# A change to a kernel

A Trainium2 kernel in Tile. Each change is traced through the code before it is run; then its result is given, and at the end why.

## The inputs

The reference program's inputs, by name, type and shape:

~~~text
L0_attn_x: float32 [1, 2048, 512]
L0_attn_w_qkv: float32 [1536, 512]
L0_attn_b_qkv: float32 [1536]
L0_attn_w_out: float32 [512, 512]
L0_attn_b_out: float32 [512]
L0_ffn_gate_W_packed: int32 [4096, 256]
L0_ffn_gate_scales: float32 [4096, 16]
L0_ffn_up_W_packed: int32 [4096, 256]
L0_ffn_up_scales: float32 [4096, 16]
L0_ffn_down_W_packed: int32 [512, 2048]
L0_ffn_down_scales: float32 [512, 128]
~~~

## The kernel

This version passes the check below. Lines that stand in the diff are not repeated here, as marked.

~~~python
# ... lines 1 to 6 stand in the diff
from concourse.masks import make_identity
from concourse._compat import with_exitstack
F32 = mybir.dt.float32
F32R = mybir.dt.float32r
F16 = mybir.dt.float16
U32 = mybir.dt.uint32
I32 = mybir.dt.int32
AF = mybir.ActivationFunctionType
ALU = mybir.AluOpType
AX = mybir.AxisListType
P = 128
S = 2048
D = 512
H = 16
HD = 32
NT = S // P
NB = S // 512
NC = 16
NQ = 4
EPS = 1e-5
# ... lines 27 to 36 stand in the diff
    PSUM = bass.MemoryType.PSUM
    def pool(stack, name, bufs=1, **kw):
        return stack.enter_context(tc.tile_pool(name=name, bufs=bufs, reuse_waits="tile", **kw))
    const = pool(ctx, "const")
    res = pool(ctx, "res")
    small = pool(ctx, "small", 2)
# ... lines 43 to 112 stand in the diff
                nc.vector.tensor_scalar(sgn, w, 12, 0x8000, ALU.logical_shift_left, ALU.bitwise_and)
                nc.vector.scalar_tensor_tensor(sgn, w, 24, sgn, ALU.logical_shift_left, ALU.bitwise_or)
                f16 = mag.bitcast(F16)
                v16 = val.rearrange("p n b -> p (n b)")
# ... lines 117 to 129 stand in the diff
                gu = psb.tile([P, 2, 512], F32, tag="b", name=f"gu_{nm}")
                xh, xl = xT[tb]
                for j, wt in enumerate((wg, wu)):
                    for k in range(4):
                        cols = slice((k // 2) * 256 + b * P, (k // 2) * 256 + (b + 1) * P)
                        mm3(
                            gu[:, j, :], wt[:, 0, k % 2, cols], wt[:, 1, k % 2, cols], xh[:, k, :], xl[:, k, :],
                            k == 0, k == 3,
                        )
                t1 = ap.tile([P, 512], F32, tag="t1", name=f"t1_{nm}")
                nc.scalar.activation(t1, gu[:, 0, :], AF.Square)
                nc.vector.scalar_tensor_tensor(t1, t1, 1.0 / GELU_B, gu[:, 0, :], ALU.add, ALU.mult)
                nc.scalar.activation(t1, t1, AF.Tanh, scale=GELU_A * GELU_B)
                t2 = ap.tile([P, 512], F32, tag="t2", name=f"t2_{nm}")
                nc.vector.scalar_tensor_tensor(t2, t1, 1.0, gu[:, 0, :], ALU.add, ALU.mult)
                nc.vector.tensor_tensor(t2, t2, gu[:, 1, :], ALU.mult)
                ih = ap.tile([P, 512], F32R, tag="ih", name=f"ih_{nm}")
                il = ap.tile([P, 512], F32R, tag="il", name=f"il_{nm}")
                nc.scalar.copy(ih, t2)
                nc.vector.tensor_tensor(il, t2, ih.bitcast(F32), ALU.subtract)
                return ih, il
            pos = {}
            def down(c, tb, b, wd, ih, il):
                for i in range(4):
                    t = 4 * tb + i
                    if b == 0:
                        pos[i] = bank(i, [P, 512], f"po_{phase}_{c}_{t}")
                    po = pos[i]
                    cols = bass.ts(i, P)
                    mm3(po, ih[:, cols], il[:, cols], wd[:, 0, b, :], wd[:, 1, b, :], b == 0, b == 1)
                    if b == 1:
# ... lines 161 to 187 stand in the diff
        with ExitStack() as st:
            qkp = pool(st, "qk")
# ... lines 190 to 205 stand in the diff
            nc.sync.dma_start(out=bv_sb, in_=bv.partition_broadcast(P))
            bo_sb = an.tile([P, D], F32, tag="avs", name="bo_sb")
            nc.sync.dma_start(out=bo_sb, in_=bo.partition_broadcast(P))
            def split(src, hi, lo):
# ... lines 210 to 220 stand in the diff
                    f = half_row(f"wv_{i}", F32).rearrange("p (k n) -> p k n", k=2)
# ... lines 222 to 259 stand in the diff
                nc.gpsimd.memset(m, 0.0)
                nc.gpsimd.affine_select(
                    out=m, in_=m, compare_op=ALU.is_ge, fill=MASKED, base=0, pattern=[[step, P]],
                    channel_multiplier=-step,
                )
                mr = qkp.tile([P, P], F32R, tag=f"mask_{nm}", name=f"maskr_{nm}")
# ... lines 266 to 350 stand in the diff
                    split(wf, w[:, 0], w[:, 1])
                    wo_of[j] = w
                w = wo_of[j]
                yield
# ... lines 355 to 416 stand in the diff
                if parts[0][0] == 0:
                    avs_of[0] = bank(2, [3 * HD, 512], f"av_{h}_{g}")
                av = avs_of[0]
                for n, (c, w, o) in enumerate(parts):
                    for b in range(2):
                        nc.tensor.matmul(
                            av[:, 512 - w :], lhsT=v[:, c, :], rhs=ph[:, b, o : o + w],
                            start=(c == 0 and b == 0), stop=(c == 4 * g + 3 and b == 1),
                        )
                if c == 4 * g + 3:
                    finish_block(h, g, av)
            def late():
# ... lines 429 to 468 stand in the diff
    L0_attn_b_qkv,
    L0_attn_w_out,
    L0_attn_b_out,
    L0_ffn_gate_W_packed,
    L0_ffn_gate_scales,
    L0_ffn_up_W_packed,
    L0_ffn_up_scales,
    L0_ffn_down_W_packed,
    L0_ffn_down_scales,
):
    import numpy as np
    import concourse.bacc as bacc
    from concourse.bass_utils import run_bass_kernel_spmd
    def rows(w):
        return np.asarray(w).reshape(NC, P, 2, 2, -1)
    def code_chunks(w):
        return rows(w).transpose(0, 4, 3, 2, 1).reshape(NC, P, 1, 512)
    def scale_chunks(s):
        return rows(s).transpose(0, 4, 3, 2, 1).reshape(NC, 8, 1, 512)
    down_codes = np.asarray(L0_ffn_down_W_packed).T.reshape(NC, P, 1, D)
    down_scales = np.asarray(L0_ffn_down_scales).T.reshape(NC, 8, 1, D)
    wqkv, bqkv = np.asarray(L0_attn_w_qkv), np.asarray(L0_attn_b_qkv)
    layout = {
        "x": np.asarray(L0_attn_x).reshape(S, D),
        "codes": np.concatenate(
            [code_chunks(L0_ffn_gate_W_packed), code_chunks(L0_ffn_up_W_packed), down_codes], axis=2
        ),
        "scales": np.concatenate(
            [scale_chunks(L0_ffn_gate_scales), scale_chunks(L0_ffn_up_scales), down_scales], axis=2
        ),
        "wqk": wqkv[: 2 * D].reshape(2, NQ, P, 2, P, 2).transpose(1, 4, 3, 5, 0, 2).reshape(NQ, P, 4, 2 * P),
        "bqk": bqkv[: 2 * D].reshape(2, NQ, P).transpose(2, 1, 0),
        "wv": wqkv[2 * D :].reshape(D, 2, P, 2).transpose(2, 1, 3, 0).reshape(P, 4, D),
        "bv": bqkv[2 * D :],
        "wo": np.asarray(L0_attn_w_out).T.reshape(NQ, P, D),
        "bo": np.asarray(L0_attn_b_out),
    }
    nc = bacc.Bacc("TRN2", target_bir_lowering=False, num_devices=1)
    arrays, t = {}, {}
    for name, a in layout.items():
        a = np.ascontiguousarray(a)
        arrays[f"in_{name}"] = a
        t[name] = nc.dram_tensor(f"in_{name}", a.shape, mybir.dt.from_np(a.dtype), kind="ExternalInput").ap()
    out = nc.dram_tensor("out_0", (S, D), F32, kind="ExternalOutput").ap()
    with tile.TileContext(nc, schedule_with_timeline_sim=True) as tc:
        macaron_kernel(
            tc, t["x"], t["codes"], t["scales"], t["wqk"], t["bqk"], t["wv"], t["bv"], t["wo"], t["bo"], out,
        )
    r = run_bass_kernel_spmd(nc, [arrays], core_ids=[0])
    return r.results[0]["out_0"].reshape(1, S, D)
~~~

## The check

Each version is built for the chip and then run in the instruction-level simulator with its race detector on. The run must end, and the outputs must be finite and agree with the reference within bounds. A version can fail by a data race, a semaphore race, a deadlock, NaN or inf, wrong values, a read of memory that it has not written, or a refusal by the build. The simulator fills memory that was never written with NaN and refuses most reads of bytes that still belong to an earlier tile. Tile gives a tile its slot at its first write; tiles of one tag take their slots in the order in which the code first writes them, while other ready work may be reordered; a deadlock over slots is found when the kernel is built.

## Change 1, to the kernel above

~~~diff
--- before.py
+++ after.py
@@ -1,6 +1,5 @@
-import itertools
 import math
-from contextlib import ExitStack
+from contextlib import ExitStack, nullcontext
 import concourse.bass as bass
 import concourse.tile as tile
 from concourse import mybir
@@ -27,10 +26,21 @@
 MASKED = -1e30
 GELU_A = 0.7978845608028654
 GELU_B = 0.044715
+OUTS = 1200
+SPRI = 0
+RPRI = 0
 PF_BUFS = 4
-LAG = 3
-HI = "AAAD"
-LO = "PDPP"
+LAG = 5
+SLACK_NS = 1000000
+TWICE = 0
+LATE0 = 2
+XN = 2
+NVEC = (0,)
+POOL_LO = 2
+LATE1 = 3000
+LATE_AT = 2000
+LOS = "DDDD"
+LEAD = 0
 @with_exitstack
 def macaron_kernel(ctx: ExitStack, tc: tile.TileContext, x, codes, scales, wqk, bqk, wv, bv, wo, bo, out):
     nc = tc.nc
@@ -43,70 +53,96 @@
     psb = pool(ctx, "psb", 2, space=PSUM)
     psm = pool(ctx, "psm", space=PSUM)
     def bank(i, shape, name):
-        tag = ("m", "m", "av", "misc")[i]
-        return psm.tile(shape, F32, tag=tag, name=name, bufs=2 if i < 2 else 1)
+        tag = "av" if i == 2 else "m"
+        return psm.tile(shape, F32, tag=tag, name=name, bufs=1 if i == 2 else 3)
     big = pool(ctx, "big")
     def xt_tile(tb, part, name):
-        tag = "ph" if part == 0 or tb == 0 else ("o", "low", "rb")[tb - 1]
-        return big.tile([P, 4, 512], F32R, tag=tag, name=name, bufs=5 if tag == "ph" else 1)
+        return big.tile([P, 4, 512], F32R, tag="ph", name=name, bufs=8)
+    def spare(name, dtype):
+        return big.tile([P, 2, 1024], dtype, tag="ex", name=name, bufs=2)
     xs = []
-    for t in range(NT):
-        xt = res.tile([P, D], F32, tag=f"x{t}", name=f"x{t}")
-        nc.sync.dma_start(out=xt, in_=x[t * P : (t + 1) * P, :])
-        xs.append(xt)
+    def load_x(n):
+        for t in range(len(xs), n):
+            xt = res.tile([P, D], F32, tag=f"x{t}", name=f"x{t}")
+            nc.sync.dma_start(out=xt, in_=x[t * P : (t + 1) * P, :])
+            xs.append(xt)
+    load_x(2)
     ident = const.tile([P, P], F32, tag="ident", name="ident")
     make_identity(nc, ident)
     ident_r = const.tile([P, P], F32R, tag="ident_r", name="ident_r")
     nc.vector.tensor_copy(ident_r, ident)
     eps = const.tile([P, 1], F32, tag="eps", name="eps")
     nc.gpsimd.memset(eps, EPS)
+    warm = const.tile([P, 1], F32, tag="warm", name="warm")
+    nc.scalar.activation(warm, eps, AF.Sqrt)
     def mm3(ps, lh, ll, rh, rl, first, last):
         nc.tensor.matmul(ps, lhsT=lh, rhs=rh, start=first, stop=False)
         nc.tensor.matmul(ps, lhsT=lh, rhs=rl, start=False, stop=False)
         nc.tensor.matmul(ps, lhsT=ll, rhs=rh, start=False, stop=last)
-    def norm_transposed(phase, tb):
+    def norm_transposed(phase, tb, row_tile, spread=False, early=False):
         nm = f"{phase}_{tb}"
         mv = small.tile([P, 4, 2], F32, tag="mv", name=f"mv_{nm}")
+        rstd = small.tile([P, 4], F32, tag="rstd", name=f"rstd_{nm}")
+        def root(i, n):
+            nc.scalar.activation(rstd[:, i : i + n], mv[:, i : i + n, 1], AF.Sqrt, bias=eps)
+            nc.vector.reciprocal(rstd[:, i : i + n], rstd[:, i : i + n])
         for i in range(4):
             st = small.tile([P, 6], F32, tag="st", name=f"st_{nm}_{i}")
             nc.vector.bn_stats(out=st, in_=xs[4 * tb + i])
-            nc.vector.bn_aggr(out=mv[:, i, :], in_=st)
-        rstd = small.tile([P, 4], F32, tag="rstd", name=f"rstd_{nm}")
-        nc.scalar.activation(rstd, mv[:, :, 1], AF.Sqrt, bias=eps)
-        nc.vector.reciprocal(rstd, rstd)
+            stats = nc.vector.bn_aggr(out=mv[:, i, :], in_=st)
+            if early:
+                root(i, 1)
+        if not early:
+            root(0, 4)
+        if spread:
+            neg = small.tile([P, 4], F32, tag="neg", name=f"neg_{nm}")
+            nc.vector.tensor_scalar(neg, mv[:, :, 0], -1.0, None, ALU.mult)
         xh = xt_tile(tb, 0, f"xh_{nm}")
         xl = xt_tile(tb, 1, f"xl_{nm}")
         for i in range(4):
-            xn = small.tile([P, D], F32, tag="xn", name=f"xn_{nm}_{i}")
-            nc.vector.tensor_scalar(
-                xn, xs[4 * tb + i], mv[:, i, 0:1], rstd[:, i : i + 1], ALU.subtract, ALU.mult
-            )
+            xn = row_tile(f"xn_{nm}_{i}")
+            if spread:
+                nc.scalar.activation(xn, xs[4 * tb + i], AF.Identity, bias=neg[:, i : i + 1])
+                nc.scalar.mul(xn, xn, rstd[:, i : i + 1])
+            else:
+                nc.vector.tensor_scalar(
+                    xn, xs[4 * tb + i], mv[:, i, 0:1], rstd[:, i : i + 1], ALU.subtract, ALU.mult
+                )
             xnv = xn.rearrange("t (jc p b) -> t jc b p", jc=2, b=2)
             pt = bank(i, [P, 4, P], f"pt_{nm}_{i}")
             for k in range(4):
                 nc.tensor.transpose(pt[:, k, :], xnv[:, k // 2, k % 2, :], ident)
             cols = bass.ts(i, P)
             nc.scalar.copy(xh[:, :, cols], pt)
-            nc.vector.tensor_tensor(xl[:, :, cols], pt, xh[:, :, cols].bitcast(F32), ALU.subtract)
-        return xh, xl
-    def ffn(phase, finish):
+            lo = nc.vector
+            if spread and LOS[tb] == "A":
+                lo = nc.gpsimd
+                full = row_tile(f"xf_{nm}_{i}").rearrange("p (k n) -> p k n", k=4)
+                nc.scalar.copy(full, pt)
+                pt = full
+            lo.tensor_tensor(xl[:, :, cols], pt, xh[:, :, cols].bitcast(F32), ALU.subtract)
+        return xh, xl, stats.ins
+    def ffn(phase, blocks, finish):
         with ExitStack() as st:
-            wp = pool(st, f"w{phase}", 2)
             dq = pool(st, f"dq{phase}", 2)
+            wp = pool(st, f"w{phase}", 1)
             ap = pool(st, f"act{phase}", 3)
+            def row_tile(name):
+                return ap.tile([P, 512], F32, tag="xn", name=name, bufs=XN)
+            wd_of = {}
             def load_codes(m, c):
                 nm = f"{phase}_{m}_{c}"
-                pk = dq.tile([P, 512], I32, tag="pk", name=f"pk_{nm}", bufs=3)
+                pk = dq.tile([P, 512], I32, tag="pk", name=f"pk_{nm}")
                 nc.sync.dma_start(out=pk, in_=codes[c, :, m, :])
-                sc = dq.tile([P, 512], F32, tag="sc", name=f"sc_{nm}", bufs=3)
+                sc = dq.tile([P, 512], F32, tag="sc", name=f"sc_{nm}")
                 nc.sync.dma_start(out=sc, in_=scales[c, :, m, :].unsqueeze(1).to_broadcast([8, 16, 512]))
                 return pk, sc
             def dequant(m, c, pk, sc):
                 nm = f"{phase}_{m}_{c}"
                 w = pk.bitcast(U32)
-                mag = dq.tile([P, 512], U32, tag="mag", name=f"mag_{nm}", bufs=1)
-                sgn = dq.tile([P, 512], U32, tag="sgn", name=f"sgn_{nm}", bufs=1)
-                val = dq.tile([P, 512, 2], F16, tag="val", name=f"val_{nm}", bufs=1)
+                mag = dq.tile([P, 512], U32, tag="mag", name=f"mag_{nm}")
+                sgn = dq.tile([P, 512], U32, tag="sgn", name=f"sgn_{nm}")
+                val = dq.tile([P, 512, 2], F16, tag="val", name=f"val_{nm}")
                 nc.vector.tensor_scalar(mag, w, 9, 0x0E00, ALU.logical_shift_left, ALU.bitwise_and)
                 nc.vector.scalar_tensor_tensor(mag, w, 21, mag, ALU.logical_shift_left, ALU.bitwise_or)
                 nc.vector.tensor_scalar(mag, mag, 0x0E000E00, 0x40004000, ALU.bitwise_and, ALU.bitwise_or)
@@ -117,13 +153,21 @@
                 nc.vector.tensor_scalar(v16, f16, 2.0, -4.0, ALU.mult, ALU.add)
                 nc.vector.tensor_tensor(v16, f16, v16, ALU.min)
                 v32 = v16.bitcast(U32)
-                nc.vector.scalar_tensor_tensor(v32, sgn, 0x80008000, v32, ALU.bitwise_and, ALU.bitwise_or)
+                last[0] = nc.vector.scalar_tensor_tensor(
+                    v32, sgn, 0x80008000, v32, ALU.bitwise_and, ALU.bitwise_or
+                ).ins
                 wf = dq.tile([P, 2, 512], F32, tag="wf", name=f"wf_{nm}")
+                end = nc.gpsimd if c == 0 and m > 0 else nc.vector
                 for b in range(2):
                     nc.vector.scalar_tensor_tensor(wf[:, b, :], val[:, :, b], 0.25, sc, ALU.mult, ALU.mult)
-                wt = wp.tile([P, 2, 2, 512], F32R, tag=f"w{m}", name=f"w_{nm}")
+                if m < 2 and c % 2 == 0:
+                    wt = spare(f"w_{nm}", F32R).rearrange("p i (b n) -> p i b n", b=2)
+                else:
+                    wt = wp.tile([P, 2, 2, 512], F32R, tag=f"w{m}", name=f"w_{nm}", bufs=1 + m // 2)
                 nc.scalar.copy(wt[:, 0], wf)
-                nc.vector.tensor_tensor(wt[:, 1], wf, wt[:, 0].bitcast(F32), ALU.subtract)
+                end.tensor_tensor(wt[:, 1], wf, wt[:, 0].bitcast(F32), ALU.subtract)
+                if m == 2:
+                    wd_of[c] = wt
                 return wt
             def gate_up(c, tb, b, wg, wu):
                 nm = f"{phase}_{c}_{tb}_{b}"
@@ -161,27 +205,47 @@
                         nc.vector.scalar_tensor_tensor(xs[t], po, 0.25, xs[t], ALU.mult, ALU.add)
                         if c == NC - 1:
                             finish(t)
-            cd = [load_codes(m, 0) for m in range(3)]
-            ws = [dequant(m, 0, *cd[m]) for m in range(3)]
+            last = [None]
+            def in_order():
+                return tc.issue_after(last[0]) if last[0] is not None else nullcontext()
+            def norm(n, tb):
+                xh, xl, last[0] = norm_transposed(f"f{phase}", tb, row_tile, spread=True, early=n == 0)
+                xT[tb] = xh, xl
+            load_x(4)
+            cd = []
+            for m, n in enumerate((4, 8, NT)):
+                cd.append(load_codes(m, 0))
+                load_x(n)
             xT = {}
+            norm(0, blocks[0])
+            ws = [dequant(0, 0, *cd[0])]
+            with in_order():
+                ws.append(dequant(1, 0, *cd[1]))
             pending = []
             for c in range(NC):
                 nxt = []
-                for tb in range(NB):
-                    if c == 0:
-                        xT[tb] = norm_transposed(f"f{phase}", tb)
+                for n, tb in enumerate(blocks):
                     for b in range(2):
-                        pending.append((c, tb, b, ws[2], *gate_up(c, tb, b, ws[0], ws[1])))
+                        pending.append((c, tb, b, gate_up(c, tb, b, ws[0], ws[1])))
                         if len(pending) > 2:
-                            down(*pending.pop(0))
-                    if c + 1 < NC and tb < 3:
-                        nxt.append(dequant(tb, c + 1, *load_codes(tb, c + 1)))
+                            p = pending.pop(0)
+                            down(*p[:3], wd_of[p[0]], *p[3])
+                        if c == 0 and b == 0 and n + 1 < NB:
+                            with in_order():
+                                norm(n + 1, blocks[n + 1])
+                    if c == 0 and n == 0:
+                        with in_order():
+                            dequant(2, 0, *cd[2])
+                    if c + 1 < NC and len(nxt) < 3 and (c > 0 or n > 0):
+                        with in_order() if c == 0 else nullcontext():
+                            nxt.append(dequant(len(nxt), c + 1, *load_codes(len(nxt), c + 1)))
                 ws = nxt
             for p in pending:
-                down(*p)
+                down(*p[:3], wd_of[p[0]], *p[3])
     qd = tc.dram_tile([2, H, HD, S], F32, name="qd")
     kd = tc.dram_tile([2, H, HD, S], F32, name="kd")
     vd = tc.dram_tile([H, P, NT, 2 * HD], F32, name="vd")
+    od = tc.dram_tile([NQ, NB, 2, P, 512], F32, name="od")
     dd = tc.dram_tile([NQ, NB, 4, 512], F32, name="dd")
     rd = tc.dram_tile([NQ, NB, 4, 512], F32, name="rd")
     def attention():
@@ -190,16 +254,29 @@
             pp = pool(st, "pp")
             an = pool(st, "an", 2)
             KR = 3 * HD
-            NQK = 3
-            q_t = [qkp.tile([P, S], F32R, tag=f"q{i}", name=f"q{i}") for i in range(NQK)]
-            k_t = [qkp.tile([P, S], F32R, tag=f"k{i}", name=f"k{i}") for i in range(NQK)]
-            v_t = [qkp.tile([P, NT, 3 * HD], F32R, tag=f"v{i}", name=f"v{i}") for i in range(2)]
+            NQK = 2
+            q_t, k_t, v_t = [], [], []
+            for i in range(NQK):
+                q_t.append(qkp.tile([P, S], F32R, tag=f"q{i}", name=f"q{i}"))
+                k_t.append(qkp.tile([P, S], F32R, tag=f"k{i}", name=f"k{i}"))
+                v_t.append(qkp.tile([P, NT, 3 * HD], F32R, tag=f"v{i}", name=f"v{i}"))
             def half_row(name, dtype=F32R):
                 return pp.tile([P, 1024], dtype, tag="pf", name=name, bufs=PF_BUFS)
             def pair(name, dtype=F32R):
                 return an.tile([P, 2, 512], dtype, tag="pair", name=name)
             def single(name):
                 return an.tile([P, 512], F32, tag="single", name=name)
+            load_ns = {"A": 0.0, "D": 0.0, "P": 0.0}
+            engines = {"A": nc.scalar, "D": nc.vector, "P": nc.gpsimd}
+            def charge(e, ns):
+                load_ns[e] += ns
+                top = max(load_ns.values())
+                for k in load_ns:
+                    load_ns[k] = max(load_ns[k], top - SLACK_NS)
+            def pick(names, costs):
+                _, e, ns = min((load_ns[e] + ns, e, ns) for e, ns in zip(names, costs))
+                charge(e, ns)
+                return engines[e]
             bqk_sb = an.tile([P, NQ, 2], F32, tag="bqk", name="bqk_sb", bufs=1)
             nc.sync.dma_start(out=bqk_sb, in_=bqk)
             bv_sb = an.tile([P, D], F32, tag="avs", name="bv_sb")
@@ -210,11 +287,12 @@
                 nc.scalar.copy(hi, src)
                 nc.vector.tensor_tensor(lo, src, hi.bitcast(F32), ALU.subtract)
             def load_wqk(j):
-                f = half_row(f"wqk_{j}", F32)
-                nc.sync.dma_start(out=f, in_=wqk[j].rearrange("p k n -> p (k n)"))
-                hi, lo = half_row(f"wqkh_{j}"), half_row(f"wqkl_{j}")
-                split(f, hi, lo)
-                return [t.rearrange("p (k n) -> p k n", k=4) for t in (hi, lo)]
+                hi, lo = (an.tile([P, 4, 2 * P], F32R, tag=f"wqk{i}", name=f"wqk{i}_{j}", bufs=1) for i in range(2))
+                for k in range(0, 4, 2):
+                    f = single(f"wqk_{j}_{k}").rearrange("p (k n) -> p k n", k=2)
+                    nc.sync.dma_start(out=f, in_=wqk[j, :, k : k + 2])
+                    split(f, hi[:, k : k + 2], lo[:, k : k + 2])
+                return hi, lo
             def load_wv():
                 hi, lo = (t[NQK - 1].rearrange("p (k n) -> p k n", k=4) for t in (q_t, k_t))
                 for i in range(2):
@@ -222,38 +300,42 @@
                     nc.sync.dma_start(out=f, in_=wv[:, 2 * i : 2 * i + 2])
                     split(f, hi[:, 2 * i : 2 * i + 2], lo[:, 2 * i : 2 * i + 2])
                 return hi, lo
-            def values_of(t, xh, xl, wvh, wvl, pv):
-                cols = bass.ts(t % 4, P)
-                for k in range(4):
-                    mm3(pv, xh[:, k, cols], xl[:, k, cols], wvh[:, k], wvl[:, k], k == 0, k == 3)
-                v32 = single(f"v32_{t}")
-                nc.vector.tensor_tensor(v32, pv, bv_sb, ALU.add)
-                v32h = v32.rearrange("p (h d) -> p h d", h=H)
-                vhl = pair(f"vhl_{t}").rearrange("p a n -> p (a n)").rearrange("p (h c d) -> p h c d", h=H, c=2)
-                nc.scalar.copy(vhl[:, :, 0, :], v32h)
-                nc.gpsimd.tensor_tensor(vhl[:, :, 1, :], v32h, vhl[:, :, 0, :].bitcast(F32), ALU.subtract)
-                nc.sync.dma_start(
-                    out=vd[:, :, t, :].rearrange("h p d -> p h d"),
-                    in_=vhl.bitcast(F32).rearrange("p h c d -> p h (c d)"),
-                )
-            def queries_keys(j, tb, w_hl, xh, xl):
+            def values(t, xh, xl, wvh, wvl):
+                pv = psb.tile([P, 2, 512], F32, tag="b", name=f"pv_{t}")
+                vhl = spare(f"vhl_{t}", F32R).rearrange("p n (h c d) -> p n h c d", h=H, c=2)
+                for n in range(2):
+                    cols = bass.ts((t + n) % 4, P)
+                    for k in range(4):
+                        mm3(pv[:, n], xh[:, k, cols], xl[:, k, cols], wvh[:, k], wvl[:, k], k == 0, k == 3)
+                    v32 = single(f"v32_{t + n}")
+                    nc.vector.tensor_tensor(v32, pv[:, n], bv_sb, ALU.add)
+                    v32h = v32.rearrange("p (h d) -> p h d", h=H)
+                    nc.scalar.copy(vhl[:, n, :, 0], v32h)
+                    nc.gpsimd.tensor_tensor(vhl[:, n, :, 1], v32h, vhl[:, n, :, 0].bitcast(F32), ALU.subtract)
+                    nc.sync.dma_start(
+                        out=vd[:, :, t + n, :].rearrange("h p d -> p h d"),
+                        in_=vhl[:, n].bitcast(F32).rearrange("p h c d -> p h (c d)"),
+                    )
+            def queries_keys(j, tb, w_hl):
                 wh, wl = w_hl
-                pq = psb.tile([P, 2, 512], F32, tag="b", name=f"pq_{j}_{tb}")
+                xh, xl = xT[tb]
+                ps = psb.tile([P, 2, 512], F32, tag="b", name=f"pq_{j}_{tb}")
                 for w, dst in ((0, qd), (1, kd)):
                     cols = bass.ts(w, P)
                     for k in range(4):
-                        mm3(pq[:, w], wh[:, k, cols], wl[:, k, cols], xh[:, k, :], xl[:, k, :], k == 0, k == 3)
+                        mm3(ps[:, w], wh[:, k, cols], wl[:, k, cols], xh[:, k, :], xl[:, k, :], k == 0, k == 3)
                     hl = pair(f"qhl_{j}_{w}_{tb}")
                     bias = bqk_sb[:, j, w : w + 1]
-                    nc.scalar.activation(hl[:, 0], pq[:, w], AF.Identity, bias=bias)
+                    nc.scalar.activation(hl[:, 0], ps[:, w], AF.Identity, bias=bias)
                     nc.vector.scalar_tensor_tensor(
-                        hl[:, 1], pq[:, w], bias, hl[:, 0].bitcast(F32), ALU.add, ALU.subtract
+                        hl[:, 1], ps[:, w], bias, hl[:, 0].bitcast(F32), ALU.add, ALU.subtract
                     )
-                    for c in range(2):
-                        nc.sync.dma_start(
-                            out=dst[c, 4 * j : 4 * j + 4, :, bass.ts(tb, 512)].rearrange("a d n -> (a d) n"),
-                            in_=hl[:, c].bitcast(F32),
-                        )
+                    charge("A", 571)
+                    charge("D", 663)
+                    nc.sync.dma_start(
+                        out=dst[:, 4 * j : 4 * j + 4, :, bass.ts(tb, 512)].rearrange("c a d n -> (a d) c n"),
+                        in_=hl.bitcast(F32),
+                    )
             masks = []
             for nm, step in (("qk", -1), ("kq", 1)):
                 m = single(f"mask_{nm}")[:, :P]
@@ -266,85 +348,63 @@
                 nc.vector.tensor_copy(mr, m)
                 masks.append(mr)
             mask_qk, mask_kq = masks
-            wvh, wvl = load_wv()
-            w_hl = load_wqk(0)
-            xT = []
-            for tb in range(NB):
-                xh, xl = norm_transposed("a", tb)
-                xT.append((xh, xl))
-                for i in range(0, 4, 2):
-                    t = 4 * tb + i
-                    pv = psb.tile([P, 2, 512], F32, tag="b", name=f"pv_{t}")
-                    for n in range(2):
-                        nc.gpsimd.tensor_tensor(xs[t + n], xs[t + n], bo_sb, ALU.add)
-                        values_of(t + n, xh, xl, wvh, wvl, pv[:, n])
-                queries_keys(0, tb, w_hl, xh, xl)
-            ones = single("ones")
-            nc.gpsimd.memset(ones, 1.0)
-            for t in k_t:
-                for c in range(4):
-                    nc.vector.tensor_copy(t[KR : KR + 2, bass.ts(c, 512)], ones[KR : KR + 2, :])
-            for t in v_t:
-                nc.vector.tensor_copy(t[:, :, 2 * HD :], ones.rearrange("p (a b) -> p a b", b=HD))
-            def load(h):
+            def load(h, g):
                 q, k = q_t[h % NQK], k_t[h % NQK]
-                for n, c in enumerate((0, 0, 1)):
-                    nc.sync.dma_start(out=q[HD * n : HD * (n + 1), :].bitcast(F32), in_=qd[c, h])
-                for n, c in enumerate((0, 1, 0)):
-                    nc.sync.dma_start(out=k[HD * n : HD * (n + 1), :].bitcast(F32), in_=kd[c, h])
+                cols = bass.ts(g, 512)
+                for t, d, one, two in ((k, kd, 2 * HD, 0), (q, qd, 0, HD)):
+                    nc.sync.dma_start(out=t[two : two + 2 * HD, cols].bitcast(F32), in_=d[:, h, :, cols])
+                    nc.sync.dma_start(out=t[one : one + HD, cols].bitcast(F32), in_=d[0, h, :, cols])
             def load_v(h):
                 nc.sync.dma_start(out=v_t[h % 2][:, :, 0 : 2 * HD].bitcast(F32), in_=vd[h])
-            def maxima(h):
+            def maxima(h, blocks):
                 q, k = q_t[h % NQK], k_t[h % NQK]
-                for g in range(NB):
+                for g in blocks:
                     parts = an.tile([P, 4, g + 1], F32, tag="parts", name=f"parts_{h}_{g}", padded_shape=[P, 4, 4])
-                    for i in range(4):
+                    for b, i in [(b, i) for b in reversed(range(g + 1)) for i in range(4)]:
                         qt = 4 * g + i
-                        n = (qt + 1) * P
-                        for kk in range(0, n, 512):
-                            w = min(512, n - kk)
-                            last = kk + w == n
-                            ps = bank(0, [P, 512], f"pm_{h}_{qt}_{kk}")
-                            nc.tensor.matmul(
-                                ps[:, :w], lhsT=q[0:KR, bass.ts(qt, P)], rhs=k[0:KR, kk : kk + w],
-                                start=True, stop=not last,
-                            )
-                            if last:
-                                nc.tensor.matmul(ps[:, w - P : w], lhsT=ident_r, rhs=mask_qk, start=False, stop=True)
-                            b = kk // 512
-                            nc.vector.tensor_reduce(parts[:, i, b : b + 1], ps[:, :w], AX.X, ALU.max)
-                            if i == 3 and last:
-                                nmax = an.tile([P, 4], F32, tag="nmax", name=f"nmax_{h}_{g}")
-                                nc.vector.tensor_reduce(nmax, parts, AX.X, ALU.max, negate=True)
-                                nm = an.tile([P, 4, 2], F32R, tag="nm", name=f"nm_{h}_{g}")
-                                nc.vector.tensor_copy(nm[:, :, 0], nmax)
-                                nc.vector.tensor_tensor(nm[:, :, 1], nmax, nm[:, :, 0].bitcast(F32), ALU.subtract)
-                                row = bank(3, [2, 512], f"row_{h}_{g}")
-                                for a in range(4):
-                                    nc.tensor.matmul(
-                                        row[:, bass.ts(a, P)], lhsT=nm[:, a, :], rhs=ident_r, start=True, stop=True
-                                    )
-                                nc.scalar.copy(q[KR : KR + 2, bass.ts(g, 512)], row)
-                            yield
-            state, wo_of, outs = [], {}, []
+                        last = b == g
+                        w = (i + 1) * P if last else 512
+                        kk = 512 * b
+                        ps = bank(0, [P, 512], f"pm_{h}_{qt}_{kk}")
+                        nc.tensor.matmul(
+                            ps[:, :w], lhsT=q[0:KR, bass.ts(qt, P)], rhs=k[0:KR, kk : kk + w],
+                            start=True, stop=not last,
+                        )
+                        if last:
+                            nc.tensor.matmul(ps[:, w - P : w], lhsT=ident_r, rhs=mask_qk, start=False, stop=True)
+                        charge("D", 70 + 1.042 * w)
+                        nc.vector.tensor_reduce(parts[:, i, b : b + 1], ps[:, :w], AX.X, ALU.max)
+                        yield w
+                    nmax = an.tile([P, 4], F32, tag="nmax", name=f"nmax_{h}_{g}")
+                    nc.vector.tensor_reduce(nmax, parts, AX.X, ALU.max, negate=True)
+                    nm = an.tile([P, 2, 4], F32R, tag="nm", name=f"nm_{h}_{g}")
+                    nc.vector.tensor_copy(nm[:, 0, :], nmax)
+                    nc.vector.tensor_tensor(nm[:, 1, :], nmax, nm[:, 0, :].bitcast(F32), ALU.subtract)
+                    charge("D", 230)
+                    rows.append((q, g, nm, f"{h}_{g}"))
+            rows = []
+            def max_row():
+                q, g, nm, name = rows.pop(0)
+                with tc.high_priority(offset=RPRI) if RPRI else nullcontext():
+                    row = bank(0, [8, P], f"row_{name}")
+                    nc.tensor.matmul(row, lhsT=nm.rearrange("p c a -> p (c a)"), rhs=ident_r, start=True, stop=True)
+                    rowc = an.tile([8, P], F32R, tag="rowc", name=f"rowc_{name}")
+                    nc.scalar.copy(rowc, row)
+                    charge("A", 160)
+                    nc.sync.dma_start(out=q[KR : KR + 2, bass.ts(g, 512)].bitcast(F32), in_=rowc.bitcast(F32))
+            wo_of, outs = {}, []
             def finish_block(h, g, av):
                 j, a = h // 4, h % 4
                 rows = slice(HD * a, HD * (a + 1))
-                if not state:
-                    state.extend(big.tile([P, S], F32, tag=t, name=t) for t in ("o", "low"))
-                o, low = state
-                cols = bass.ts(g, 512)
                 avs = an.tile([3 * HD, 512], F32, tag="avs", name=f"avs_{h}_{g}")
                 nc.scalar.copy(avs, av)
-                nc.sync.dma_start(out=o[rows, cols], in_=avs[0:HD, :])
-                nc.sync.dma_start(out=low[rows, cols], in_=avs[HD : 2 * HD, :])
+                charge("A", 478)
+                nc.sync.dma_start(out=od[j, g, :, rows, :], in_=avs[0 : 2 * HD, :])
                 nc.sync.dma_start(out=dd[j, g, a], in_=avs[2 * HD : 2 * HD + 1, :])
                 if a == 3:
                     outs.append(project_out(j, g))
             def project_out(j, g):
-                o, low = state
-                cols = bass.ts(g, 512)
-                if g == 0:
+                if j not in wo_of:
                     wf = single(f"wof_{j}")
                     nc.sync.dma_start(out=wf, in_=wo[j])
                     w = an.tile([P, 2, 512], F32R, tag="wo", name=f"wo_{j}", bufs=1)
@@ -355,62 +415,75 @@
                 den = an.tile([P, 16], F32, tag="den", name=f"den_{j}_{g}")
                 flat = lambda t: t[j, g].rearrange("a (p f) -> (a p) f", f=16)
                 nc.sync.dma_start(out=den, in_=flat(dd))
+                parts = pair(f"ov_{j}_{g}", F32)
+                nc.sync.dma_start(out=parts, in_=od[j, g].rearrange("c p n -> p c n"))
                 yield
                 yield
                 nc.vector.reciprocal(den, den)
                 nc.sync.dma_start(out=flat(rd), in_=den)
                 rb = single(f"rb_{j}_{g}")
-                for a in range(4):
-                    nc.sync.dma_start(out=rb[HD * a : HD * (a + 1), :], in_=rd[j, g, a].partition_broadcast(HD))
+                nc.sync.dma_start(out=rb, in_=rd[j, g].unsqueeze(1).to_broadcast([4, HD, 512]))
                 yield
                 yield
-                nc.gpsimd.tensor_tensor(o[:, cols], o[:, cols], low[:, cols], ALU.add)
-                nc.gpsimd.tensor_tensor(o[:, cols], o[:, cols], rb, ALU.mult)
+                o = single(f"o_{j}_{g}")
+                pick("PD", [1225, 602]).tensor_tensor(o, parts[:, 0], parts[:, 1], ALU.add)
+                pick("PD", [1225, 602]).tensor_tensor(o, o, rb, ALU.mult)
                 ohl = pair(f"ohl_{j}_{g}")
-                nc.scalar.copy(ohl[:, 0], o[:, cols])
-                nc.gpsimd.tensor_tensor(ohl[:, 1], o[:, cols], ohl[:, 0].bitcast(F32), ALU.subtract)
+                nc.scalar.copy(ohl[:, 0], o)
+                charge("A", 520)
+                pick("PD", [1225, 602]).tensor_tensor(ohl[:, 1], o, ohl[:, 0].bitcast(F32), ALU.subtract)
                 yield
-                for i in range(4):
-                    t = 4 * g + i
-                    po = bank(3, [P, 512], f"pp_{j}_{t}")
-                    c = bass.ts(i, P)
-                    mm3(po, ohl[:, 0, c], ohl[:, 1, c], w[:, 0], w[:, 1], True, True)
-                    nc.vector.tensor_tensor(xs[t], po, xs[t], ALU.add)
+                for i in range(0, 4, 2):
+                    po = psb.tile([P, 2, 512], F32, tag="b", name=f"pp_{j}_{g}_{i}")
+                    for n in range(2):
+                        c = bass.ts(i + n, P)
+                        mm3(po[:, n], ohl[:, 0, c], ohl[:, 1, c], w[:, 0], w[:, 1], True, True)
+                    for n in range(2):
+                        t = 4 * g + i + n
+                        nc.vector.tensor_tensor(xs[t], po[:, n], xs[t], ALU.add)
+                        charge("D", 602)
                     yield
-            count = [0, 0]
-            def engine(pattern, which):
-                count[which] += 1
-                return pattern[count[which] % len(pattern)]
-            def attend(h):
+            def attend(h, blocks):
                 q, k, v = q_t[h % NQK], k_t[h % NQK], v_t[h % 2]
-                for g in range(NB):
+                for g in blocks:
                     units = [[(c, 512, 0), (c + 1, 512, 512)] for c in range(0, 4 * g, 2)]
                     units += [[(4 * g, 512, 0), (4 * g + 1, 384, 512)], [(4 * g + 2, 256, 0), (4 * g + 3, 128, 256)]]
                     for parts in units:
                         c0 = parts[0][0]
                         n = parts[1][1] + parts[1][2]
-                        ps = psb.tile([P, 1024], F32, tag="b", name=f"ps_{h}_{g}_{c0}")
-                        for c, w, o in parts:
-                            nc.tensor.matmul(
-                                ps[:, o : o + w], lhsT=k[0 : KR + 2, bass.ts(c, P)],
-                                rhs=q[0 : KR + 2, (g + 1) * 512 - w : (g + 1) * 512],
-                                start=True, stop=(c < 4 * g),
-                            )
-                            if c >= 4 * g:
-                                nc.tensor.matmul(ps[:, o : o + P], lhsT=ident_r, rhs=mask_kq, start=False, stop=True)
-                        pf = half_row(f"pf_{h}_{g}_{c0}", F32)
-                        nc.scalar.activation(pf[:, :n], ps[:, :n], AF.Exp, scale=1.0 / math.sqrt(HD))
-                        ph = big.tile([P, 2, 1024], F32R, tag="ph", name=f"ph_{h}_{g}_{c0}", bufs=5)
-                        if engine(HI, 0) == "A":
-                            nc.scalar.copy(ph[:, 0, :n], pf[:, :n])
-                        else:
-                            nc.vector.tensor_copy(ph[:, 0, :n], pf[:, :n])
-                        lo = nc.vector if engine(LO, 1) == "D" else nc.gpsimd
-                        lo.tensor_tensor(ph[:, 1, :n], pf[:, :n], ph[:, 0, :n].bitcast(F32), ALU.subtract)
+                        with tc.high_priority(offset=SPRI) if SPRI else nullcontext():
+                            ps = psb.tile([P, 1024], F32, tag="b", name=f"ps_{h}_{g}_{c0}")
+                            for c, w, o in parts:
+                                nc.tensor.matmul(
+                                    ps[:, o : o + w], lhsT=k[0 : KR + 2, bass.ts(c, P)],
+                                    rhs=q[0 : KR + 2, (g + 1) * 512 - w : (g + 1) * 512],
+                                    start=True, stop=(c < 4 * g),
+                                )
+                                if c >= 4 * g:
+                                    nc.tensor.matmul(ps[:, o : o + P], lhsT=ident_r, rhs=mask_kq, start=False, stop=True)
+                            pf = half_row(f"pf_{h}_{g}_{c0}", F32)
+                            nc.scalar.activation(pf[:, :n], ps[:, :n], AF.Exp, scale=1.0 / math.sqrt(HD))
+                            if xT:
+                                ph = spare(f"ph_{h}_{g}_{c0}", F32R)
+                            else:
+                                ph = big.tile([P, 2, 1024], F32R, tag="ph", name=f"ph_{h}_{g}_{c0}", bufs=8)
+                            charge("A", 51 + 0.833 * n)
+                            hi = pick("AD", [93 + 0.833 * n, 70 + 0.52 * n])
+                            if hi is nc.scalar:
+                                if TWICE:
+                                    nc.scalar.activation(ph[:, 0, :n], ps[:, :n], AF.Exp, scale=1.0 / math.sqrt(HD))
+                                else:
+                                    nc.scalar.copy(ph[:, 0, :n], pf[:, :n])
+                            else:
+                                nc.vector.tensor_copy(ph[:, 0, :n], pf[:, :n])
+                            lo = pick("DP", [68 + 1.042 * n, 2.25 * n])
+                            lo.tensor_tensor(ph[:, 1, :n], pf[:, :n], ph[:, 0, :n].bitcast(F32), ALU.subtract)
                         pending.append((h, g, v, parts, ph))
                         while len(pending) > LAG:
                             weigh(*pending.pop(0))
-                        yield
+                        yield n
+                    if h and h + 2 < H:
+                        load(h + 2, g)
             pending = []
             avs_of = {}
             def weigh(h, g, v, parts, ph):
@@ -429,40 +502,85 @@
                 for j in range(1, NQ):
                     w_hl = load_wqk(j)
                     for tb in range(NB):
-                        queries_keys(j, tb, w_hl, *xT[tb])
+                        queries_keys(j, tb, w_hl)
                         yield
+                xT.clear()
             def step(it, n=1):
                 for _ in range(n):
                     next(it, None)
-            load(0)
-            load(1)
+            up, down = range(NB), range(NB - 1, -1, -1)
+            ones = single("ones")
+            nc.gpsimd.memset(ones, 1.0)
+            for t in v_t:
+                nc.vector.tensor_copy(t[:, :, 2 * HD :], ones.rearrange("p (a b) -> p a b", b=HD))
+            def key_ones(h):
+                for c in range(4):
+                    nc.vector.tensor_copy(k_t[h][KR : KR + 2, bass.ts(c, 512)], ones[KR : KR + 2, :])
+            key_ones(0)
+            wvh, wvl = load_wv()
+            w_hl = load_wqk(0)
+            ahead = maxima(0, up)
+            xT = []
+            for tb in range(NB):
+                xh, xl, _ = norm_transposed("a", tb, lambda name: half_row(name, F32)[:, :D])
+                xT.append((xh, xl))
+                queries_keys(0, tb, w_hl)
+                load(0, tb)
+                for i in range(0, 4, 2):
+                    for n in range(2):
+                        t = 4 * tb + i + n
+                        nc.gpsimd.tensor_tensor(xs[t], xs[t], bo_sb, ALU.add)
+                    values(4 * tb + i, xh, xl, wvh, wvl)
+                    for _ in range(2):
+                        step(ahead, tb)
+                        if rows:
+                            max_row()
+            key_ones(1)
             load_v(0)
+            for g in down:
+                load(1, g)
             rest = late()
-            for n, _ in enumerate(maxima(0)):
-                if n % 3 == 2:
+            for n, _ in enumerate(ahead):
+                if n % 2 == 0 and n < 2 * LATE0:
                     step(rest)
-            step(rest, 100)
+                if rows:
+                    max_row()
+            max_row()
+            cols = {"late": LATE_AT, "outs": 0}
+            done = 0
             for h in range(H):
-                if h + 2 < H:
-                    load(h + 2)
-                ahead = maxima(h + 1) if h + 1 < H else iter(())
-                for n, _ in enumerate(attend(h)):
+                ahead = maxima(h + 1, down) if h + 1 < H else iter(())
+                start, ahead_done = done, LEAD
+                for n, w in enumerate(attend(h, down if h else up)):
+                    done += w
                     if n == LAG and h + 1 < H:
                         load_v(h + 1)
-                    step(ahead, 2)
-                    for _ in range(2):
-                        if outs and next(outs[0], 0) == 0:
+                    if rows:
+                        max_row()
+                    while ahead_done < done - start:
+                        ahead_done += next(ahead, 1 << 20)
+                    if outs and cols["outs"] <= done:
+                        cols["outs"] = done + OUTS
+                        if next(outs[0], 0) == 0:
                             outs.pop(0)
+                    if cols["late"] <= done:
+                        cols["late"] += LATE1
+                        step(rest)
+                if h == 0:
+                    for g in down:
+                        load(2, g)
                 step(ahead, 100)
+                while rows:
+                    max_row()
             for p in pending:
                 weigh(*p)
             for o in outs:
                 step(o, 100)
     def store(t):
         nc.sync.dma_start(out=out[t * P : (t + 1) * P, :], in_=xs[t])
-    ffn(1, lambda t: None)
+    ffn(1, range(NB), lambda t: None)
     attention()
-    ffn(2, store)
+    ffn(2, range(NB - 1, -1, -1), store)
 def kernel(
     L0_attn_x,
     L0_attn_w_qkv,
~~~

### Trace

**Step 1. Inventory, in diff order.**
- Imports: `itertools` out, `nullcontext` in. New constants: LAG 5, XN 2, SPRI/RPRI/TWICE/LEAD 0, LOS "DDDD".
- `bank`: tag "m" has 3 slots, "av" 1, "misc" is gone. "ph" has 8 slots; new tag "ex" has 2.
- `load_x` staged; `warm`; `norm_transposed` gains row_tile, spread, early and returns `stats.ins`.
- ffn: pool sizes, `dequant` weights in "ex" or w0/w1, `wd_of`, `issue_after` edges, norms moved between downs.
- DRAM tile `od`. Attention: two q/k pairs, blockwise `load`, `values`, `queries_keys`, `maxima`, `max_row`, `project_out`, `attend`, a new prologue and main loop. ffn 2 runs blocks downwards.

**Step 2. PSUM.** "b" is 2 slots of [P,2,512] F32, 4 banks; "m" 3, "av" 1: 8 banks. `pos[0..3]` takes m, m, av, m, exactly all four.

**Step 3. Does a norm between the two downs deadlock?** At c=0, n=1, b=0 the pending list reaches 3, so down(0,0,0) writes `pos`, filling m and av. Then norm(2) wants `pt` slots, which are freed only by down(0,0,1), later in the code. That down needs ih/il of gate_up(0,0,1), already emitted, and `wd_of[0]`, filled at n=0. None of it needs norm(2). The transposes are simply not ready, and other ready work may pass them. pos of block 1 is queued after pt of norm(2); pt is freed by the xh copy and xl subtract, which need one of the 8 ph slots, all distinct in this phase. No cycle.

**Step 4. Do the `issue_after` edges close a cycle?** `last[0]` is either the last `bn_aggr` of a norm, which reads only st, computed from xs, or the final sign operation of a dequant, which needs pk, mag, sgn, val. Norm(3)'s vector work follows dequant(0,1), which follows norm(2)'s bn_aggr. The bn_aggr never waits on pt. pk has two slots for three loads, and pk_2 waits only for dequant(0,0). The chain is acyclic.

**Step 5. Weight slots.** c=0 gate and up fill both ex slots; c=1 uses w0, w1; c=2 returns to ex, emitted in c=1 after all c=0 gate_ups. w2 has two slots: chunk c+2 is made at n=2 of c+1, after the lagging downs of c ended at n=1. `len(nxt) < 3` gives three dequants at n=1,2,3 for c=0 and n=0,1,2 afterwards.

**Step 6. Space, attention.** res 32768; big 10·8192 = 81920; const 1088; small 256: 116032. qk: 4·8192 + 2·6144 + 1024 = 46080. pp 16384. an: pair 8192, single 4096, avs 4096, wqk 8192, wo 4096, bqk 32, parts 128, nmax 64, nm 64, rowc 1024, den 128 = 30112. Total 208608 against about 212,800 (about 208 KiB), about 4,200 spare. Even padding the small tiles to 128 bytes would add under 2 KiB. The ffn phase adds 28+32+28 KiB to 113.3 KiB, about 201 KiB.

**Step 7. `ones` held in a two-slot tag.** `ones` takes a "single" slot and is read last by `key_ones(1)`, which overwrites wvl in `k_t[1]` and so waits for every `values`. Those use `v32` singles, 16 of them, plus two for wqk. Slots come from a free pool, so the other slot serves them in turn; each v32 is freed by its copy and subtract. A strict rotation would deadlock here, but allocation is from free slots. This is a real risk point.

**Step 8. Blockwise loads.** k: two=0 gives rows 0:64 = parts 0,1, and one=64 gives part 0, matching (0,1,0). q: rows 0:32 part 0, 32:96 parts 0,1, matching (0,0,1). A [2,32,512] source into [64,512] resembles the scales load, [8,16,512] into [128,512].

**Step 9. Prologue trips.** `step(ahead, tb)` four times per tb: 0, 4, 8, 12 units. Block g has 4(g+1) units: 4, 8, 12. So at tb=1 only block 0 is read, at tb=2 block 1, at tb=3 block 2, all loaded. The remaining 16 run after; each finished block's row is popped, and the last `max_row()` finds g=3.

**Step 10. `max_row`.** nm [P,2,4] gives lhsT [128,8], row [8,128], row index c·4+a. Flat order c, a, p equals q[96:98, 512 columns]. nm was written by vector as F32R. The DMA's shapes, [2,512] from [8,128], hold 1024 elements each.

**Step 11. Overwriting heads.** In attend(h≥1), blocks go 3..0; after block g, `load(h + 2, g)` replaces columns of block g, while later blocks read only k blocks below g. h=0 runs upwards and reloads afterwards. All 40 maxima units are exhausted by `step(ahead, 100)`, and `while rows` drains. v: at n=5, after five h-1 pops at n=0..4, `load_v(h + 1)` follows every old weigh in the code.

**Step 12. Two ex slots against LAG 5.** While xT is non-empty, ph of unit u+2 waits for weigh(u), written after unit u+5. weigh(u) needs ph(u), v and av only, so it can run early. pf and ps back up behind, but weigh needs neither. Late: 2 steps, then 6 in h=0, and the clearing step near 32000 columns, in h=1; j=1 data precedes load(4) in attend(2).

**Step 13. Output side.** Each head writes od[j,g,:,rows] from avs rows 0:64 (hi, lo), summed in project_out after the fourth head. rb from [4,32,512] puts a on rows 32a. In `project_out`, rb and o fit the two single slots; wqk's hi and lo need the wqk slots, freed by the earlier queries. GpSimd picks touch SBUF only; po goes to vector.

**Step 14. Operands.** `nc.scalar.mul` with rstd [P,1] corresponds to a per-partition scale operand, which ScalarE accepts as "ScalarE: Activation LUTs" in the Trainium skill describes. (x−mean)·rstd is unchanged. `LOS` never selects "A", so PSUM stays off GpSimd.

**Step 15. Weighing.** No fault was found. The riskiest new access is `key_ones(1)` reading `ones` across the v32 rotation, closed by free-pool allocation; second is pt against pos, closed by down's independence of norm(2). The forecast is that it should pass, with deadlock the remaining doubt.

Verdict before the run: it passes the check (chance of passing: 80 in 100).

### Result

The version passed the check.

## Why change 1 passed

A near version was refused by the build:

~~~text
ValueError: I-180 (InstTensorTensor): ins[0], tensor 'pt_f1_0_0_174', is in PSUM, which the Pool engine (nc.gpsimd) cannot read or write, and the compiler refuses it. Issue this instruction on nc.vector or nc.scalar, or give it a tensor in SBUF
  line 575, in macaron_kernel: ffn(1, range(NB), lambda t: None)
  line 214, in ffn: norm(0, blocks[0])
  line 206, in norm: xh, xl, last[0] = norm_transposed(f"f{phase}", tb, row_tile, spread=True, early=n == 0)
  line 117, in norm_transposed: lo.tensor_tensor(xl[:, :, cols], pt, xh[:, :, cols].bitcast(F32), ALU.subtract)
~~~

From that version to this one:

~~~diff
--- before.py
+++ after.py
@@ -35,9 +35,10 @@
 TWICE = 0
 LATE0 = 2
-XN = 4
+XN = 2
 NVEC = (0,)
 POOL_LO = 2
 LATE1 = 3000
 LATE_AT = 2000
+LOS = "DDDD"
 LEAD = 0
 @with_exitstack
@@ -114,5 +115,10 @@
             cols = bass.ts(i, P)
             nc.scalar.copy(xh[:, :, cols], pt)
-            lo = nc.gpsimd if spread else nc.vector
+            lo = nc.vector
+            if spread and LOS[tb] == "A":
+                lo = nc.gpsimd
+                full = row_tile(f"xf_{nm}_{i}").rearrange("p (k n) -> p k n", k=4)
+                nc.scalar.copy(full, pt)
+                pt = full
             lo.tensor_tensor(xl[:, :, cols], pt, xh[:, :, cols].bitcast(F32), ALU.subtract)
         return xh, xl, stats.ins
@@ -123,5 +129,5 @@
             ap = pool(st, f"act{phase}", 3)
             def row_tile(name):
-                return ap.tile([P, 512], F32, tag="xn", name=name, bufs=2)
+                return ap.tile([P, 512], F32, tag="xn", name=name, bufs=XN)
             wd_of = {}
             def load_codes(m, c):
~~~

The new norm can most easily break in `lo.tensor_tensor(xl[:, :, cols], pt, ...)`. `pt` comes from `bank`, a PSUM pool, and this version introduces the `spread=True` path that moves work off the vector engine. The near version wrote `lo = nc.gpsimd if spread else nc.vector`. Its first FFN norm therefore gave the Pool engine `pt_f1_0_0_174`, and the build refused it because that engine cannot read or write PSUM. The message states this rule, and the Trainium skill's PSUM page says the same.

This version starts with `lo = nc.vector` and takes Pool only under `if spread and LOS[tb] == "A"`. With `LOS = "DDDD"`, `tb` from 0 to 3 always finds "D", so every subtract of `pt` is on vector. Were a letter "A", `nc.scalar.copy(full, pt)` and `pt = full` would first move the data to SBUF; that branch was not run. Attention calls the norm without `spread`, so it stays on vector too.

The other new Pool work reads SBUF: `end.tensor_tensor` takes `wf` and `wt`, and the `pick("PD", ...)` and `pick("DP", ...)` calls take `parts`, `o`, `rb`, `ohl`, `pf` and `ph`. The projection's PSUM tile `po` is added on `nc.vector`.

On a chip. No chip run of this version is shown, and a pass in the simulator leaves that open.

The trace in hindsight. The forecast was right. Step 14 decided it: "`LOS` never selects "A", so PSUM stays off GpSimd". Step 13 checked the Pool picks in the projection. Step 15 ranked `key_ones(1)` and the `pt` against `pos` slots as riskiest; the near run shows the engine choice for `pt` to be a build-time risk as well.

Step 5 is false in "the lagging downs of c ended at n=1". Two entries of chunk c remain pending, and the two gate_ups of n=0 in chunk c+1 pop both, so they end at n=0. The conclusion holds.

Step 7 rested on slots coming from a free pool, and step 3 on ready work passing blocked transposes. The pass settles that this program builds without deadlock and fits, as step 6 summed.

To carry over. When a change moves an elementwise step to the Pool engine, trace each operand to its pool, and check that any PSUM tile is first copied to SBUF by scalar or vector, or that the step stays on one of those.
